# Start-up of the pre-layernorm GAT/GCN/LSTM kernel: finer first input groups, reordered first statistics and an early ScalarE activation

A Trainium2 kernel in raw Bass, reviewed for correctness before it was run.

## The reference

~~~python
import numpy as np
import jax
import jax.numpy as jnp
def _softmax(x, axis=-1):
    return jax.nn.softmax(x, axis=axis)
def _gelu(x):
    return jax.nn.gelu(x, approximate=True)
def _silu(x):
    return jax.nn.silu(x)
def _sigmoid(x):
    return jax.nn.sigmoid(x)
def _layernorm(x, axis=-1, eps=1e-05):
    m = jnp.mean(x, axis=axis, keepdims=True)
    v = jnp.var(x, axis=axis, keepdims=True)
    return (x - m) / jnp.sqrt(v + eps)
def _scatter_add(tgt, idx, src, axis=0):
    return tgt.at[idx].add(src)
def _segment_sum(src, seg, n):
    return jax.ops.segment_sum(src, seg, n)
kernel_name = 'mk_adj_preln_d2_adj_r2_09d77f'
def setup_inputs(seed: int=0):
    np.random.seed(seed)
    _w = jnp.asarray
    def _rec_inputs():
        import jax
        import jax.numpy as jnp
        _gk = jax.random.key(seed)
        x = -0.0002928 + 1 * jax.random.normal(jax.random.fold_in(_gk, 1), (32, 256, 128), jnp.float32)
        _a = jax.random.bernoulli(jax.random.fold_in(_gk, 2), 0.015625, (256, 256))
        _a = jnp.logical_or(_a, jnp.swapaxes(_a, -1, -2))
        _a = jnp.logical_or(_a, jnp.eye(256, dtype=bool))
        _af = _a.astype(jnp.float32)
        adj = _af
        return (x, adj)
    x, adj = _rec_inputs()
    def _L0_gnn_setup():
        import jax, jax.numpy as jnp
        import numpy as np
        ALPHA = 0.2
        key = jax.random.key(seed)
        k1, k2, k3, k4 = jax.random.split(key, 4)
        B, N, Fin, Fout = (8, 1024, 128, 128)
        h = jax.random.normal(k1, (B, N, Fin), dtype=jnp.float32)
        adj = jax.random.randint(k2, (N, N), 0, 2).astype(jnp.float32)
        adj = jnp.maximum(adj, jnp.eye(N, dtype=jnp.float32))
        def xavier(k, shape, gain=1.414):
            fan_in, fan_out = (shape[0], shape[1])
            a = gain * np.sqrt(6.0 / (fan_in + fan_out))
            return jax.random.uniform(k, shape, dtype=jnp.float32, minval=-a, maxval=a)
        W = xavier(k3, (Fin, Fout))
        a = xavier(k4, (2 * Fout, 1))
        return {'h': h, 'adj_matrix': adj, 'W': W, 'a': a}
    _L0_gnn_all = _L0_gnn_setup()
    _L0_gnn_in = {k: v for k, v in _L0_gnn_all.items() if k in ('W', 'a')}
    del _L0_gnn_all
    def _L1_gnn_setup():
        import jax, jax.numpy as jnp
        import numpy as np
        B, T, D, H = (64, 1024, 128, 128)
        MAX_SKIP = 4
        def _lstm_last(Wih, Whh, bih, bhh, xs):
            N, _, Hd = xs.shape
            bias = bih + bhh
            def step(carry, x_t):
                h, c = carry
                g = x_t @ Wih.T + h @ Whh.T + bias
                i, f, gg, o = jnp.split(g, 4, axis=-1)
                c = jax.nn.sigmoid(f) * c + jax.nn.sigmoid(i) * jnp.tanh(gg)
                h = jax.nn.sigmoid(o) * jnp.tanh(c)
                return ((h, c), None)
            init = (jnp.zeros((N, Hd), xs.dtype), jnp.zeros((N, Hd), xs.dtype))
            (h_last, _), _ = jax.lax.scan(step, init, jnp.swapaxes(xs, 0, 1))
            return h_last
        key = jax.random.key(seed)
        ks = jax.random.split(key, 8)
        s = 0.05
        x = jax.random.normal(ks[0], (B, T, D), jnp.float32)
        adj = jax.random.uniform(ks[1], (T, T), jnp.float32) / T
        Wg0 = jax.random.normal(ks[2], (D, H), jnp.float32) * s
        bg0 = jnp.zeros((H,), jnp.float32)
        Wg1 = jax.random.normal(ks[3], (H, H), jnp.float32) * s
        bg1 = jnp.zeros((H,), jnp.float32)
        Wih = jax.random.normal(ks[4], (MAX_SKIP, 4 * H, H), jnp.float32) * s
        Whh = jax.random.normal(ks[5], (MAX_SKIP, 4 * H, H), jnp.float32) * s
        bih = jax.random.normal(ks[6], (MAX_SKIP, 4 * H), jnp.float32) * s
        bhh = jax.random.normal(ks[7], (MAX_SKIP, 4 * H), jnp.float32) * s
        return dict(x=x, adj=adj, Wg0=Wg0, bg0=bg0, Wg1=Wg1, bg1=bg1, Wih=Wih, Whh=Whh, bih=bih, bhh=bhh)
    _L1_gnn_all = _L1_gnn_setup()
    _L1_gnn_in = {k: v for k, v in _L1_gnn_all.items() if k in ('Wg0', 'bg0', 'Wg1', 'bg1', 'Wih', 'Whh', 'bih', 'bhh')}
    del _L1_gnn_all
    return {'x': x, 'adj': adj, 'L0_gnn_W': _L0_gnn_in['W'], 'L0_gnn_a': _L0_gnn_in['a'], 'L1_gnn_Wg0': _L1_gnn_in['Wg0'], 'L1_gnn_bg0': _L1_gnn_in['bg0'], 'L1_gnn_Wg1': _L1_gnn_in['Wg1'], 'L1_gnn_bg1': _L1_gnn_in['bg1'], 'L1_gnn_Wih': _L1_gnn_in['Wih'], 'L1_gnn_Whh': _L1_gnn_in['Whh'], 'L1_gnn_bih': _L1_gnn_in['bih'], 'L1_gnn_bhh': _L1_gnn_in['bhh']}
def reference(x, adj, L0_gnn_W, L0_gnn_a, L1_gnn_Wg0, L1_gnn_bg0, L1_gnn_Wg1, L1_gnn_bg1, L1_gnn_Wih, L1_gnn_Whh, L1_gnn_bih, L1_gnn_bhh):
    import jax
    import jax.numpy as jnp
    def _L0_gnn_ref(h, adj_matrix, W, a):
        import jax, jax.numpy as jnp
        import numpy as np
        ALPHA = 0.2
        Fout = W.shape[1]
        Wh = jnp.einsum('bnf,fo->bno', h, W)
        a1, a2 = (a[:Fout, 0], a[Fout:, 0])
        s1 = Wh @ a1
        s2 = Wh @ a2
        e = s1[:, :, None] + s2[:, None, :]
        e = jnp.where(e >= 0, e, ALPHA * e)
        e = jnp.where(adj_matrix[None] == 0, -jnp.inf, e)
        attention = jax.nn.softmax(e, axis=-1)
        h_prime = jnp.einsum('bij,bjo->bio', attention, Wh)
        return h_prime
    def _L1_gnn_ref(x, adj, Wg0, bg0, Wg1, bg1, Wih, Whh, bih, bhh):
        import jax, jax.numpy as jnp
        import numpy as np
        B, T, D, H = (64, 1024, 128, 128)
        MAX_SKIP = 4
        def _lstm_last(Wih, Whh, bih, bhh, xs):
            N, _, Hd = xs.shape
            bias = bih + bhh
            def step(carry, x_t):
                h, c = carry
                g = x_t @ Wih.T + h @ Whh.T + bias
                i, f, gg, o = jnp.split(g, 4, axis=-1)
                c = jax.nn.sigmoid(f) * c + jax.nn.sigmoid(i) * jnp.tanh(gg)
                h = jax.nn.sigmoid(o) * jnp.tanh(c)
                return ((h, c), None)
            init = (jnp.zeros((N, Hd), xs.dtype), jnp.zeros((N, Hd), xs.dtype))
            (h_last, _), _ = jax.lax.scan(step, init, jnp.swapaxes(xs, 0, 1))
            return h_last
        h = jax.nn.relu(jnp.einsum('ts,bsh->bth', adj, x @ Wg0 + bg0))
        h = jax.nn.relu(jnp.einsum('ts,bsh->bth', adj, h @ Wg1 + bg1))
        Bv, Tv, Hd = h.shape
        for p in range(1, MAX_SKIP + 1):
            nw = Tv // p
            wins = h[:, :nw * p, :].reshape(Bv * nw, p, Hd)
            last = _lstm_last(Wih[p - 1], Whh[p - 1], bih[p - 1], bhh[p - 1], wins)
            idx = jnp.arange(nw) * p + (p - 1)
            h = h.at[:, idx, :].set(last.reshape(Bv, nw, Hd))
        return h
    h = jnp.maximum(_layernorm(x, axis=-1), 0.0)
    x = x + _L0_gnn_ref(h, adj, L0_gnn_W, L0_gnn_a)
    h = jnp.maximum(_layernorm(x, axis=-1), 0.0)
    x = x + _L1_gnn_ref(h, adj, L1_gnn_Wg0, L1_gnn_bg0, L1_gnn_Wg1, L1_gnn_bg1, L1_gnn_Wih, L1_gnn_Whh, L1_gnn_bih, L1_gnn_bhh)
    return x
_drawn_inputs = setup_inputs
def setup_inputs(seed=0):
    import zlib
    import numpy as np
    out = dict(_drawn_inputs(seed))
    spreads = {'L1_gnn_bg0': (0.0, 0.1), 'L1_gnn_bg1': (0.0, 0.289)}
    factors = {'L1_gnn_Whh': 8.0, 'L1_gnn_bih': 3.65, 'L1_gnn_bhh': 3.596}
    for name, (base, spread) in spreads.items():
        noise = np.random.default_rng([zlib.crc32(name.encode()), seed]).standard_normal(out[name].shape)
        drawn = base * np.exp(spread * noise) if base else spread * noise
        out[name] = jnp.asarray(drawn.astype(out[name].dtype))
    for name, factor in factors.items():
        out[name] = (out[name] * factor).astype(out[name].dtype)
    return out
~~~

## The kernel before

This version passed the check below.

Parts that the change does not touch are left out, as marked.

~~~python
import concourse.bass as bass
from concourse import mybir
from contextlib import ExitStack
def preln_gat_gcn_lstm_kernel(
    nc: bass.Bass,
    x: bass.AP,
    adj: bass.AP,
    adj_t: bass.AP,
    w_gat: bass.AP,
    w_gat_t: bass.AP,
    a_gat: bass.AP,
    w_gcn0: bass.AP,
    b_gcn0: bass.AP,
    w_gcn1: bass.AP,
    b_gcn1: bass.AP,
    w_ih_t: bass.AP,
    w_hh_t: bass.AP,
    b_ih_t: bass.AP,
    b_hh_t: bass.AP,
    out: bass.AP,
):
    fp32 = mybir.dt.float32
    fp32r = mybir.dt.float32r
    ALU = mybir.AluOpType
    ACT = mybir.ActivationFunctionType
    B, N, D = x.shape
    P = 128
    assert D == P and N == 2 * P
    TILES = B * N // P
    PAIRS = B // 2
    NODES = B * N
    QUARTER = TILES // 4
    X_GROUPS = [(0, 8), (8, 8)] + [(c * QUARTER, QUARTER) for c in range(1, 4)]
    PN = 2 * N
    EPS = 1e-5
    SLOPE = 0.2
    SLOPE_RATIO = SLOPE / (1.0 - SLOPE)
    MASKED = -1e30
    SKIPS = 4
    GCN_LOADS = 10
    GATES = 4
    I, F, G, O = range(GATES)
    x_v = x.rearrange("b (u p) f -> p (b u) f", p=P)
    out_v = out.rearrange("b (u p) f -> p (b u) f", p=P)
    ctx = ExitStack()
    with ctx:
        def sb(name, shape, dt=fp32):
            return ctx.enter_context(nc.sbuf_tensor(name, shape, dt))
        def sem(name):
            return ctx.enter_context(nc.semaphore(name))
        xs = sb("xs", [P, TILES, D])
        with ExitStack() as first_skips:
            wl_of = [[first_skips.enter_context(nc.sbuf_tensor(f"wl_{part}0", [P, 2, 2, GATES * D], fp32r))]
                     for part in ("hi", "lo")]
        result0 = sb("result0", [P, 2, 8 * N])
        for part, name in zip(wl_of, ("hi", "lo")):
            part.append(sb(f"wl_{name}1", [P, 2, 2, GATES * D], fp32r))
        work = sb("work", [P, 8192])
        s_hi = sb("s_hi", [P, 4, 512], fp32r)
        s_lo = sb("s_lo", [P, 4, 512], fp32r)
        v_norm = sb("v_norm", [P, 4, D])
        with ExitStack() as raw:
            adj_raw = raw.enter_context(nc.sbuf_tensor("adj_raw", [P, 2, N], fp32))
            adjT_raw = raw.enter_context(nc.sbuf_tensor("adjT_raw", [P, 2, N], fp32))
        adjP_hi = sb("adjP_hi", [P, 2, N], fp32r)
        adjP_lo = sb("adjP_lo", [P, 2, N], fp32r)
        adj_neg = sb("adj_neg", [P, 2, N])
        adjT_hi = sb("adjT_hi", [P, 2, N], fp32r)
        adjT_lo = sb("adjT_lo", [P, 2, N], fp32r)
        wext = sb("wext", [P, D + 1])
        wa2 = sb("wa2", [P, P])
        wt = sb("wt", [P, D])
        a12 = sb("a12", [P, 2])
        wg_raw = sb("wg_raw", [P, 2, D])
        wg_hi = sb("wg_hi", [P, 2, D], fp32r)
        wg_lo = sb("wg_lo", [P, 2, D], fp32r)
        b_raw = sb("b_raw", [96, 2, D])
        b_full = sb("b_full", [96, 2, D])
        b0_parts = sb("b0_parts", [96, D], fp32r)
        b1_parts = sb("b1_parts", [64, 4, D], fp32r)
        rs_full = sb("rs_full", [P, N])
        rs_parts = sb("rs_parts", [96, N], fp32r)
        ones = sb("ones", [P, P], fp32r)
        ident = sb("ident", [P, P])
        ident_r = sb("ident_r", [P, P], fp32r)
        bl_raw = sb("bl_raw", [P, 2, SKIPS * GATES])
        bl = sb("bl", [P, SKIPS * GATES])
        stats = sb("stats", [P, 2, TILES, 6])
        shift = sb("shift", [P, 2, TILES])
        scale = sb("scale", [P, 2, TILES])
        ln_a = sb("ln_a", [P, TILES])
        ln_b = sb("ln_b", [P, TILES])
        ln_c = sb("ln_c", [P, TILES])
        half = sb("half", [P, TILES])
        m2 = sb("m2", [P, 4, 4])
        vtop = sb("vtop", [P, 4])
        vneg = sb("vneg", [P, 4])
        negm = sb("negm", [P, 4])
        ebias = sb("ebias", [P, 4, 4])
        rinv = sb("rinv", [P, 4])
        with ExitStack() as early:
            def sb_early(name, shape):
                return early.enter_context(nc.sbuf_tensor(name, shape, fp32))
            hT = sb_early("hT", [P, 512])
# ... lines 105 to 109 left out
        with ExitStack() as parts_end:
            h_lo = parts_end.enter_context(nc.sbuf_tensor("h_lo", [P, NODES], fp32r))
# ... lines 112 to 114 left out
        R_C, R_TC, R_IG, R_H = 4, 5, 6, 7
        RUN = [0, 22, 43]
        RUNS = [22, 21, 21]
        def one_row(r):
            return lw[:, 1, r, :]
        ps = ctx.enter_context(nc.psum_tensor("ps", [P, 8, 512], fp32))
# ... lines 121 to 124 left out
        psA = ps[:, 6:8, 0:2 * (D + 2)]
        x_in = [sem(f"x_in{c}") for c in range(len(X_GROUPS))]
        gat_w_in = sem("gat_w_in")
        wext_in = sem("wext_in")
# ... lines 129 to 131 left out
        lstm_w_in = sem("lstm_w_in")
        ident_ok = sem("ident_ok")
        pool_step = sem("pool_step")
        b_zero = sem("b_zero")
# ... lines 136 to 183 left out
        BESIDE = 4
# ... lines 185 to 201 left out
        ROUNDS = ([(2, 8 * i, 8 * i + 4) for i in range(B // 8)]
                  + [(3, (16 * i, u), (16 * i, u + 1)) for i in range(B // 16) for u in (0, 2)]
                  + [(4, 16 * i, 16 * i + 8) for i in range(B // 16)])
        LAST = 4
# ... lines 206 to 244 left out
        result_of = [result[:, i, :] for result in (result0, result1) for i in range(2)]
        def wl(part, p, m):
            return wl_of[part][(p - 1) // 2][:, (p - 1) % 2, m, :]
        block = ctx.enter_context(nc.Block())
        @block.sync
        def _(sp):
            for (lo, cnt), arrived in zip(X_GROUPS, x_in):
                sp.dma_start(xs[:, lo:lo + cnt, :], x_v[:, lo:lo + cnt, :]).then_inc(arrived, 16)
            sp.dma_start(wraw[:, 0], w_ih_t).then_inc(lstm_w_in, 16)
# ... lines 254 to 259 left out
        def _(pool):
# ... lines 261 to 267 left out
            nc.gpsimd.nop().then_inc(b_zero, 1)
            done(nc.gpsimd.memset(ident[:, :], 0.0))
            nc.gpsimd.affine_select(out=ident[:, :], in_=ident[:, :], compare_op=ALU.not_equal, fill=1.0, base=0,
                                    pattern=[[-1, P]], channel_multiplier=1).then_inc(ident_ok, 1)
            nc.gpsimd.memset(wh[:, :, :, D + 1:D + 2], 1.0)
            nc.gpsimd.memset(ones[:, :].bitcast(fp32), 1.0).then_inc(ones_ok, 1)
            done(nc.gpsimd.memset(half[:, :], -0.5))
            def norm_scale(which, lo, cnt):
                st = stats[:, which, lo:lo + cnt, :]
                me, qe, mo, qo = st[:, :, 1], st[:, :, 2], st[:, :, 4], st[:, :, 5]
                a, b, d = (v[:, 0:cnt] for v in (ln_a, ln_b, ln_c))
                sc, sh = scale[:, which, lo:lo + cnt], shift[:, which, lo:lo + cnt]
                done(nc.gpsimd.tensor_tensor(b, me, mo, ALU.subtract))
                done(nc.gpsimd.tensor_tensor(d, b, b, ALU.mult))
                done(nc.gpsimd.tensor_scalar(d, d, 0.25, EPS, ALU.mult, ALU.add))
                done(nc.gpsimd.tensor_tensor(b, qe, qo, ALU.add))
                done(nc.gpsimd.tensor_scalar(b, b, 1.0 / D, 0.0, ALU.mult, ALU.add))
                done(nc.gpsimd.tensor_tensor(a, b, d, ALU.add))
                done(nc.gpsimd.tensor_tensor(sc, a, half[:, 0:cnt], ALU.pow))
                done(nc.gpsimd.tensor_tensor(b, me, mo, ALU.add))
                done(nc.gpsimd.tensor_scalar(b, b, -0.5, 0.0, ALU.mult, ALU.add))
                nc.gpsimd.tensor_tensor(sh, b, sc, ALU.mult).then_inc(ln_ok, cnt // 4)
                pool.wait_ge(ln_ok, which * PAIRS + (lo + cnt) // 4)
            for lo, cnt in X_GROUPS:
                pool.wait_ge(stats_ok, lo + cnt)
                norm_scale(0, lo, cnt)
            pool.wait_ge(gcn_w_in, GCN_LOADS * 16)
            done(nc.gpsimd.tensor_copy(wg_hi[:, :, :], wg_raw[:, :, :]))
            nc.gpsimd.tensor_tensor(wg_lo[:, :, :], wg_raw[:, :, :], wg_hi[:, :, :].bitcast(fp32), ALU.subtract)
            nc.gpsimd.tensor_copy(ident_r[:, :], ident[:, :])
            nc.gpsimd.tensor_tensor(bl[:, :], bl_raw[:, 0], bl_raw[:, 1], ALU.add)
            done(nc.gpsimd.tensor_copy(b_full[:, :, :].bitcast(fp32r), b_raw[:, :, :]))
            done(nc.gpsimd.tensor_copy(b0_parts[0:32], b_full[0:32, 0]))
            done(nc.gpsimd.tensor_tensor(b0_parts[32:64], b_raw[32:64, 0], b_full[32:64, 0], ALU.subtract))
            done(nc.gpsimd.tensor_copy(b0_parts[64:96], b_full[64:96, 0]))
            for k in range(4):
                done(nc.gpsimd.tensor_copy(b1_parts[0:32, k], b_full[0:32, 1]))
                done(nc.gpsimd.tensor_tensor(b1_parts[32:64, k], b_raw[32:64, 1], b_full[32:64, 1], ALU.subtract))
            nc.gpsimd.nop().then_inc(b_ok, 1)
            pool.wait_ge(adjT_ok, 1)
            for part, placed in ((adjT_hi, adjP_hi), (adjT_lo, adjP_lo)):
                by_t = part[:, :, 0:252].rearrange("p u (a q j) -> p u j q a", q=3, j=4)
                for u in range(2):
                    to = placed[:, u].rearrange("p (j m) -> p j m", j=4)
                    for q in range(3):
                        nc.gpsimd.tensor_copy(to[:, :, RUN[q]:RUN[q] + 21], by_t[:, u, :, q, :].bitcast(fp32))
                ins = nc.gpsimd.tensor_copy(placed.rearrange("p u (j m) -> p u j m", j=4)[:, :, :, 21],
                                            part[:, :, 252:256].bitcast(fp32))
            done(ins)
            nc.gpsimd.nop().then_inc(adjP_ok, 1)
            pool.wait_ge(lstm_w_in, 32)
            for w in range(2):
                for i in range(2):
                    done(nc.gpsimd.tensor_copy(wl_of[0][i][:, :, w], wraw[:, w, 2 * i:2 * i + 2]))
                    ins = nc.gpsimd.tensor_tensor(wl_of[1][i][:, :, w], wraw[:, w, 2 * i:2 * i + 2],
                                                  wl_of[0][i][:, :, w].bitcast(fp32), ALU.subtract)
                ins.then_inc(wl_ok, 1)
                pool.wait_ge(wl_ok, w + 1)
            for c in range(4):
                pool.wait_ge(stats_ok, TILES + (c + 1) * QUARTER)
                norm_scale(1, c * QUARTER, QUARTER)
        @block.scalar
        def _(act):
            act.dma_start(wt[:, :], w_gat_t).then_inc(gat_w_in, 16)
            act.dma_start(a12[:, :], a_gat).then_inc(gat_w_in, 16)
            act.dma_start(wext[:, 0:D], w_gat).then_inc(wext_in, 16)
            act.dma_start(adj_raw[:, :, :], adj.rearrange("(u p) n -> p u n", p=P)).then_inc(adj_in, 16)
            act.dma_start(adjT_raw[:, :, :], adj_t.rearrange("(u p) n -> p u n", p=P)).then_inc(adjT_in, 16)
            act.dma_start(wg_raw[:, 0], w_gcn0).then_inc(gcn_w_in, 16)
            act.dma_start(wg_raw[:, 1], w_gcn1).then_inc(gcn_w_in, 16)
            act.dma_start(bl_raw[:, 0], b_ih_t.rearrange("f s g -> f (s g)")).then_inc(gcn_w_in, 16)
            act.dma_start(bl_raw[:, 1], b_hh_t.rearrange("f s g -> f (s g)")).then_inc(gcn_w_in, 16)
            act.wait_ge(b_zero, 1)
            for l, b in enumerate((b_gcn0, b_gcn1)):
                for r in (0, 32, 64):
                    act.dma_start(b_raw[r:r + 1, l, :], b.rearrange("(o f) -> o f", o=1)).then_inc(gcn_w_in, 16)
            def normalise(which, q, which_tiles, s_v):
                for k in which_tiles:
                    i = q * 4 + k
                    ins = nc.scalar.activation(v_norm[:, k, :],
                                               xs[:, bass.ds(i, 1), :].rearrange("p o f -> p (o f)"), ACT.Relu,
                                               scale=scale[:, which, bass.ds(i, 1)],
                                               bias=shift[:, which, bass.ds(i, 1)])
                ins.then_inc(s_v, 1)
            def first_norm(t, ph, live):
                if live(0):
                    if isinstance(t, int):
                        act.wait_ge(ln_ok, t + 1 if t < 6 else PAIRS)
                    after(act, a_T, t, 0)
                    normalise(0, t, range(4), a_v)
            def early_a(t, ph, live):
                if live(1):
                    act.wait_ge(a_W, t)
                    after(act, a_att, t - 4, 0)
                    nc.scalar.activation(
                        wh[:, (ph - 1) % 4, :, 0:D + 1].rearrange("p (b u) f -> p b u f", b=2),
                        psW.rearrange("p b (u f) -> p b u f", u=2), ACT.Copy).then_inc(a_wh, 1)
                if live(0):
                    act.wait_ge(a_T, t + 1)
                    after(act, a_S, t, 0)
                    nc.scalar.activation(hT[:, :], psT, ACT.Relu).then_inc(a_hT, 1)
                if live(2):
                    m = (ph - 2) % 4
                    act.wait_ge(a_bias, t - 1)
                    after(act, a_PT, t - 5, 0)
                    for k in range(4):
                        ins = nc.scalar.activation(prob[:, m, k], score[:, m, k], ACT.Exp, scale=1.0 - SLOPE,
                                                   bias=ebias[:, m, k:k + 1])
                    ins.then_inc(a_exp, 1)
            def late_a(t, ph, live):
                if live(3):
                    act.wait_ge(a_PT, t - 2)
                    after(act, a_att, t - 3, 0)
                    nc.scalar.activation(pT[:, :, :].rearrange("p k i -> p (k i)"),
                                         psPT.rearrange("p b n -> p (b n)"), ACT.Copy).then_inc(a_pT, 1)
            def phase_a(t, ph, live):
                behind = (t - 1, ph - 1, lambda s: live(s + 1))
                early_a(*behind)
                first_norm(t, ph, live)
                late_a(*behind)
            act.wait_ge(ones_ok, 1)
            def phase_b(t, ph, live):
                if live(6):
                    act.wait_ge(one_cell, t - 5)
                    nc.scalar.activation(one_row(R_TC), one_row(R_C), ACT.Tanh).then_inc(one_act, 1)
                if live(5):
                    for j, g in enumerate((I, G, O)):
                        act.wait_ge(one_gate, t * 3 + (j + 1 - 15))
                        if g == O:
                            after(act, one_h, t - 5, 0)
                        nc.scalar.activation(one_row(g), ps[:, 4 + g, :], ACT.Tanh if g == G else ACT.Sigmoid,
                                             bias=bl[:, g:g + 1]).then_inc(one_act, 1)
                for s in (4, 3, 2, 1):
                    if not live(s):
                        continue
                    act.wait_ge(b_mm[s], t - s + 1)
                    if s == 4:
                        dst = h_hi[:, bass.ds((t - 4) * PN, PN)]
                    else:
                        dst = s_hi[:, s, :]
                        after(act, b_mm[s + 1], t - s, 0)
                    nc.scalar.activation(dst, ps[:, s - 1, :], ACT.Copy if s in (1, 3) else ACT.Relu).then_inc(b_hi[s], 1)
                if live(0):
                    after(act, b_lo[0], t, 0)
                    if isinstance(t, int) and t == 0:
                        act.wait_ge(a_T, PAIRS)
                    act.wait_ge(ln_ok, t + (PAIRS + 1))
                    normalise(1, t, range(4), b_v)
            ticks(act, 5, 4, phase_a, beside=phase_b, lag=1)
            ticks(act, 6, 1, phase_b, first=BESIDE)
            act.wait_ge(wl_ok, 2)
            def cell_tanh(r, k, par):
                cols = cols_of(r, par)
                act.wait_ge(c_cell[par], h_base[r] + k + 1)
                nc.scalar.activation(lw[:, par, R_TC, 0:cols], lw[:, par, R_C, 0:cols], ACT.Tanh
                                     ).then_inc(c_act[par], 1)
            def gate(r, k, par, g):
                p, cols = steps_of(r), cols_of(r, par)
                j = ([I, G, O] if k == 0 else [I, G, F, O]).index(g)
                before = 0 if k == 0 else 3 + 4 * (k - 1)
                act.wait_ge(c_gate[par], gate_base[r] + before + j + 1)
                if k == 0 and g == O and r > 0:
                    act.wait_ge(c_h[par], h_base[r])
                nc.scalar.activation(lw[:, par, g, 0:cols], ps[:, 4 * par + g, 0:cols],
                                     ACT.Tanh if g == G else ACT.Sigmoid,
                                     bias=bl[:, (p - 1) * GATES + g:(p - 1) * GATES + g + 1]
                                     ).then_inc(c_act[par], 1)
            for r in range(len(ROUNDS)):
                p = steps_of(r)
                for g in (I, G, O):
                    gate(r, 0, 0, g)
                cell_tanh(r, 0, 0)
                if r > 0:
                    cell_tanh(r - 1, steps_of(r - 1) - 1, 1)
                else:
                    act.wait_ge(one_h, PAIRS)
                for g in (I, G, O):
                    gate(r, 0, 1, g)
                cell_tanh(r, 0, 1)
                for k in range(1, p):
                    for par in range(2):
                        for g in (I, G, F, O):
                            gate(r, k, par, g)
                        if (k, par) != (p - 1, 1):
                            cell_tanh(r, k, par)
            cell_tanh(len(ROUNDS) - 1, LAST - 1, 1)
            with act.Fori(0, PAIRS // 2) as q:
                act.wait_ge(d_out, q * 2 + 2)
                act.dma_start(out_v[:, bass.ds(q * 8 + 4, 4), :], xs[:, bass.ds(q * 8 + 4, 4), :]).then_inc(stored, 16)
        @block.vector
        def _(dve):
            n = 0
            def done(ins):
                nonlocal n
                n += 1
                ins.then_inc(dve_step, 1)
                dve.wait_ge(dve_step, n)
            def first_statistics(c, part):
                dve.wait_ge(x_in[c], 16)
                for k in range(8):
                    i = X_GROUPS[c][0] + part * 8 + k
                    nc.vector.bn_stats(stats[:, 0, i, :], xs[:, i, :]).then_inc(stats_ok, 1)
            first_statistics(0, 0)
            first_statistics(1, 0)
            dve.wait_ge(wa_ps, 1)
            nc.vector.tensor_scalar(wext[:, D:D + 1], ps[:, 0, 0:1], -1.0, None, ALU.mult)
            nc.vector.tensor_copy(wa2[:, :], ps[:, 0, 1:2].to_broadcast([P, P])).then_inc(wa_ok, 1)
            first_statistics(2, 0)
            dve.wait_ge(adj_in, 16)
            done(nc.vector.tensor_scalar(adj_neg[:, :, :], adj_raw[:, :, :], 0.0, MASKED, ALU.is_equal, ALU.mult))
            def adj_parts():
                dve.wait_ge(adjT_in, 16)
                done(nc.vector.tensor_copy(adjT_hi[:, :, :], adjT_raw[:, :, :]))
                nc.vector.tensor_tensor(adjT_lo[:, :, :], adjT_raw[:, :, :], adjT_hi[:, :, :].bitcast(fp32),
                                        ALU.subtract).then_inc(adjT_ok, 1)
            def row_sum_parts():
                dve.wait_ge(rs_ps, 1)
                nc.vector.tensor_copy(rs_full[:, :].bitcast(fp32r), ps[:, 7, 0:N]).then_inc(rs_full_ok, 1)
                dve.wait_ge(rs_full_ok, 1)
                nc.vector.tensor_copy(rs_parts[0:64], rs_full[0:64])
                nc.vector.tensor_tensor(rs_parts[64:96], ps[64:96, 7, 0:N], rs_full[64:96], ALU.subtract
                                        ).then_inc(rs_ok, 1)
            base = n + 1
            def phase_a(t, ph, live):
                def statistics(k):
                    if live(5):
                        if k == 0:
                            dve.wait_ge(a_x1, (t - 5) * 2 + 2)
                        i = (t - 5) * 4 + k
                        nc.vector.bn_stats(stats[:, 1, bass.ds(i, 1), :].rearrange("p o s -> p (o s)"),
                                           xs[:, bass.ds(i, 1), :].rearrange("p o f -> p (o f)")
                                           ).then_inc(stats_ok, 1)
                for k in range(0):
                    statistics(k)
                def scores(k):
                    b, u, m = k // 2, k % 2, (ph - 1) % 4
                    return nc.vector.tensor_tensor_reduce(
                        out=score[:, m, k], in0=psS[:, b * N:(b + 1) * N], in1=adj_neg[:, u, :],
                        scale=SLOPE_RATIO, scalar=-3e38, op0=ALU.add, op1=ALU.max, accum_out=m2[:, m, k:k + 1])
                def row_maximum(k):
                    m = (ph - 2) % 4
                    minus_a1 = wh[:, m, :, D]
                    if k:
                        dve.wait_ge(dve_step, (t - 2) * 3 + (base + k))
                    if k == 0:
                        nc.vector.scalar_tensor_tensor(vtop[:, :], m2[:, m, :], 1.0 / SLOPE_RATIO, minus_a1, ALU.mult,
                                                       ALU.subtract).then_inc(dve_step, 1)
                    elif k == 1:
                        nc.vector.tensor_scalar(vneg[:, :], vtop[:, :], -SLOPE, None, ALU.mult).then_inc(dve_step, 1)
                    elif k == 2:
                        nc.vector.scalar_tensor_tensor(negm[:, :], vtop[:, :], -1.0, vneg[:, :], ALU.mult,
                                                       ALU.min).then_inc(dve_step, 1)
                    else:
                        nc.vector.tensor_tensor(ebias[:, m, :], negm[:, :], minus_a1, ALU.subtract
                                                ).then_inc(a_bias, 1)
                if live(1):
                    dve.wait_ge(a_S, t)
                for k in range(4):
                    if live(2):
                        row_maximum(k)
                    if live(1):
                        ins = scores(k)
                if live(1):
                    ins.then_inc(a_t, 1)
                for k in range(0, 2):
                    statistics(k)
                if live(1):
                    dve.wait_ge(a_wh, t)
                    dve.wait_ge(a_t, t)
                    for k in range(4):
                        m, b = (ph - 1) % 4, k // 2
                        ins = nc.vector.scalar_tensor_tensor(score[:, m, k], psS[:, b * N:(b + 1) * N],
                                                             wh[:, m, k, D:D + 1], score[:, m, k], ALU.max, ALU.add)
                    ins.then_inc(a_z, 1)
                if live(4):
                    dve.wait_ge(a_att, t - 3)
                    pa = psA.rearrange("p b (u f) -> p b u f", u=2)
                    nc.vector.reciprocal(rinv[:, :].rearrange("p (b u) -> p b u", b=2),
                                         pa[:, :, :, D + 1]).then_inc(a_x1, 1)
                    for k in range(2, 4):
                        statistics(k)
                    dve.wait_ge(a_x1, (t - 4) * 2 + 1)
                    for k in range(4):
                        xt = xs[:, bass.ds((t - 4) * 4 + k, 1), :].rearrange("p o f -> p (o f)")
                        ins = nc.vector.scalar_tensor_tensor(xt, pa[:, k // 2, k % 2, 0:D], rinv[:, k:k + 1], xt,
                                                             ALU.mult, ALU.add)
                    ins.then_inc(a_x1, 1)
                else:
                    for k in range(2, 4):
                        statistics(k)
                if isinstance(t, int) and t == 1:
                    adj_parts()
                if isinstance(t, int) and t == 3:
                    row_sum_parts()
                if isinstance(t, int) and t < 5:
                    first_statistics((t + 5) // 2, (t + 1) % 2)
            def phase_b(t, ph, live):
                if live(6):
                    hi, lo = (h[:, bass.ds((t - 6) * PN, PN)] for h in (h_hi, h_lo))
                    dve.wait_ge(one_act, t * 4 - 20)
                    after(dve, one_lo, t - 6, 0)
                    o, tc = (one_row(n_).rearrange("p (b j m) -> p j b m", b=2, j=4) for n_ in (O, R_TC))
                    to = one_row(R_H).rearrange("p (j m) -> p j m", j=4)
                    for q in range(3):
                        run = slice(RUN[q], RUN[q] + RUNS[q])
                        run2 = slice(2 * RUN[q], 2 * (RUN[q] + RUNS[q]))
                        ins = nc.vector.tensor_tensor(to[:, :, run2].rearrange("p j (a b) -> p j b a", b=2),
                                                      o[:, :, :, run], tc[:, :, :, run], ALU.mult)
                    ins.then_inc(one_h, 1)
                    dve.wait_ge(one_h, t - 5)
                    nc.vector.tensor_copy(hi, one_row(R_H)).then_inc(one_hi, 1)
                if live(5):
                    dve.wait_ge(one_act, t * 4 - 18)
                    nc.vector.tensor_tensor(one_row(R_C), one_row(I), one_row(G), ALU.mult).then_inc(one_cell, 1)
                if live(6):
                    dve.wait_ge(one_hi, t - 5)
                    nc.vector.tensor_tensor(lo, one_row(R_H), hi.bitcast(fp32), ALU.subtract).then_inc(one_lo, 1)
                for s in (4, 3, 2, 1):
                    if not live(s):
                        continue
                    dve.wait_ge(b_hi[s], t - s + 1)
                    if s == 4:
                        hi = h_hi[:, bass.ds((t - 4) * PN, PN)]
                        dst = h_lo[:, bass.ds((t - 4) * PN, PN)]
                    else:
                        hi, dst = s_hi[:, s, :], s_lo[:, s, :]
                        after(dve, b_mm[s + 1], t - s, 0)
                    if s in (1, 3):
                        ins = nc.vector.tensor_tensor(dst, ps[:, s - 1, :], hi.bitcast(fp32), ALU.subtract)
                    else:
                        ins = nc.vector.scalar_tensor_tensor(dst, ps[:, s - 1, :], 0.0, hi.bitcast(fp32), ALU.max,
                                                             ALU.subtract)
                    ins.then_inc(b_lo[s], 1)
                if live(0):
                    v = v_norm[:, :, :].rearrange("p k f -> p (k f)")
                    dve.wait_ge(b_v, t + 1)
                    after(dve, b_mm[1], t, 0)
                    nc.vector.tensor_copy(s_hi[:, 0, :], v).then_inc(b_hi[0], 1)
                    dve.wait_ge(b_hi[0], t + 1)
                    nc.vector.tensor_tensor(s_lo[:, 0, :], v, s_hi[:, 0, :].bitcast(fp32),
                                            ALU.subtract).then_inc(b_lo[0], 1)
            ticks(dve, 5, 4, phase_a, beside=phase_b)
            ticks(dve, 6, 1, phase_b, first=BESIDE)
            def row(r, par, n_):
                return lw[:, par, n_, 0:cols_of(r, par)]
            def acts(r, k, par, n_):
                dve.wait_ge(c_act[par], acts_before(r, k) + n_)
            def places(r, k, par):
                cols = cols_of(r, par)
                if k < steps_of(r) - 1:
                    return s_hi[:, par, 0:cols], s_lo[:, par, 0:cols], lambda v: v[:, 0:cols]
                return (window_cols(h_hi, r, par, k), window_cols(h_lo, r, par, k),
                        lambda v: like_window(v, r, par))
            def part_hi(r, k, par):
                hi, lo, shaped = places(r, k, par)
                acts(r, k, par, GATES if k == 0 else 5)
                nc.vector.tensor_tensor(hi, shaped(lw[:, par, O, :]), shaped(lw[:, par, R_TC, :]), ALU.mult
                                        ).then_inc(c_hi[par], 1)
            def full_h(r, k, par):
                nc.vector.tensor_tensor(row(r, par, R_H), row(r, par, O), row(r, par, R_TC), ALU.mult
                                        ).then_inc(c_h[par], 1)
            def part_lo(r, k, par):
                hi, lo, shaped = places(r, k, par)
                dve.wait_ge(c_hi[par], part_base[r] + k + 1)
                dve.wait_ge(c_h[par], h_base[r] + k + 1)
                nc.vector.tensor_tensor(lo, shaped(lw[:, par, R_H, :]), hi.bitcast(fp32), ALU.subtract
                                        ).then_inc(c_lo[par], 1)
# ... lines 635 to 641 left out
            def result_h(r, par):
                acts(r, LAST - 1, par, 5)
                o, tc = (like_window(lw[:, par, n_, :], r, par) for n_ in (O, R_TC))
                to_result(r, par, LAST - 1, lambda to, part: nc.vector.tensor_tensor(to, part(o), part(tc), ALU.mult)
                          ).then_inc(c_h[par], 1)
            def join(r, k, par):
                hi, lo = (window_cols(h, r, par, k).bitcast(fp32) for h in (h_hi, h_lo))
                to_result(r, par, k, lambda to, part: nc.vector.tensor_tensor(to, part(hi), part(lo), ALU.add))
            def cell(r, k, par):
                c, ig = row(r, par, R_C), row(r, par, R_IG)
# ... lines 652 to 707 left out
        def _(pe):
            pe.wait_ge(gat_w_in, 32)
            nc.tensor.matmul(ps[:, 0, 0:2], wt[:, :], a12[:, :], start=True, stop=True).then_inc(wa_ps, 1)
            pe.wait_ge(ident_ok, 1)
            pe.wait_ge(wa_ok, 1)
            pe.wait_ge(wext_in, 16)
            def adj_row_sums():
                pe.wait_ge(ones_ok, 1)
                pe.wait_ge(adjT_ok, 1)
                for j in range(4):
                    u, part = j % 2, (adjT_hi, adjT_lo)[j // 2]
                    ins = nc.tensor.matmul(ps[:, 7, 0:N], ones[:, :], part[:, u, :], start=(j == 0), stop=(j == 3))
                ins.then_inc(rs_ps, 1)
            def phase_a(t, ph, live):
# ... lines 722 to 734 left out
                if live(0):
                    pe.wait_ge(a_v, t + 1)
                    after(pe, a_hT, t, 0)
                    for k in range(4):
                        ins = nc.tensor.transpose(psT[:, k * P:(k + 1) * P], v_norm[:, k, :], ident[:, :])
                    ins.then_inc(a_T, 1)
                if live(4):
# ... lines 742 to 751 left out
                if live(3):
                    pe.wait_ge(a_exp, t - 2)
                    after(pe, a_pT, t - 3, 0)
                    for k in range(4):
                        b, ui = k // 2, k % 2
                        for uj in range(2):
                            ins = nc.tensor.transpose(psPT[:, b, uj * N + ui * P:uj * N + (ui + 1) * P],
                                                      prob[:, (ph - 3) % 4, k, uj * P:(uj + 1) * P], ident[:, :])
                    ins.then_inc(a_PT, 1)
            def product(dst, w, v, start, stop):
# ... lines 762 to 816 left out
            for r in range(len(ROUNDS)):
# ... lines 818 to 827 left out
                for k in range(p):
                    for par in range(2):
# ... lines 830 to 842 left out
                        if k > 0:
                            pe.wait_ge(c_hi[par], part_base[r] + k)
                            for g in gates:
                                for part in weights(p, 1, g):
                                    nc.tensor.matmul(ps[:, 4 * par + g, 0:cols], part, s_hi[:, par, 0:cols],
                                                     start=False, stop=False)
                            pe.wait_ge(c_lo[par], part_base[r] + k)
# ... lines 850 to 852 left out
            for q in range(PAIRS):
# ... lines 854 to 862 left out
                for k in range(4):
                    c = (4 * (q % 4) + k) * P
                    ins = nc.tensor.transpose(ps[:, q % 4, k * P:(k + 1) * P], result_of[q // 4][:, c:c + P],
                                              ident[:, :])
                ins.then_inc(d_T, 1)
def kernel(x, adj, L0_gnn_W, L0_gnn_a, L1_gnn_Wg0, L1_gnn_bg0, L1_gnn_Wg1, L1_gnn_bg1, L1_gnn_Wih, L1_gnn_Whh,
# ... lines 869 to 884 left out
    for name, a in ins.items():
        arrays[f"in_{name}"] = a
        args.append(nc.dram_tensor(f"in_{name}", a.shape, mybir.dt.from_np(a.dtype), kind="ExternalInput").ap())
    args.append(nc.dram_tensor("result", x.shape, mybir.dt.from_np(x.dtype), kind="ExternalOutput").ap())
# ... lines 889 to 892 left out
~~~

## The change

The change shortens the time before the first pair of graphs enters the pipeline. The first eight-tile load of `x` becomes two loads of four tiles, so statistics, scale and shift for pair 0 can be ready after half the data. The vector engine takes the GAT weight products right after those two groups, then continues with the later ones. ScalarE also runs one tiny Relu on a column of `ident` while it waits, so that the start-up cost of its first activation is paid before real data arrives.

~~~diff
--- before.py
+++ after.py
@@ -29,9 +29,10 @@
     TILES = B * N // P
     PAIRS = B // 2
     NODES = B * N
     QUARTER = TILES // 4
-    X_GROUPS = [(0, 8), (8, 8)] + [(c * QUARTER, QUARTER) for c in range(1, 4)]
+    X_GROUPS = [(0, 4), (4, 4), (8, 8)] + [(c * QUARTER, QUARTER) for c in range(1, 4)]
+    FIRST = 3
     PN = 2 * N
     EPS = 1e-5
     SLOPE = 0.2
     SLOPE_RATIO = SLOPE / (1.0 - SLOPE)
@@ -340,8 +341,10 @@
             act.wait_ge(b_zero, 1)
             for l, b in enumerate((b_gcn0, b_gcn1)):
                 for r in (0, 32, 64):
                     act.dma_start(b_raw[r:r + 1, l, :], b.rearrange("(o f) -> o f", o=1)).then_inc(gcn_w_in, 16)
+            act.wait_ge(ident_ok, 1)
+            nc.scalar.activation(v_norm[:, 0, 0:1], ident[:, 0:1], ACT.Relu)
             def normalise(which, q, which_tiles, s_v):
                 for k in which_tiles:
                     i = q * 4 + k
                     ins = nc.scalar.activation(v_norm[:, k, :],
@@ -461,19 +464,20 @@
                 nonlocal n
                 n += 1
                 ins.then_inc(dve_step, 1)
                 dve.wait_ge(dve_step, n)
-            def first_statistics(c, part):
+            def first_statistics(c, part=0):
                 dve.wait_ge(x_in[c], 16)
-                for k in range(8):
+                for k in range(min(8, X_GROUPS[c][1])):
                     i = X_GROUPS[c][0] + part * 8 + k
                     nc.vector.bn_stats(stats[:, 0, i, :], xs[:, i, :]).then_inc(stats_ok, 1)
-            first_statistics(0, 0)
-            first_statistics(1, 0)
+            first_statistics(0)
+            first_statistics(1)
             dve.wait_ge(wa_ps, 1)
             nc.vector.tensor_scalar(wext[:, D:D + 1], ps[:, 0, 0:1], -1.0, None, ALU.mult)
             nc.vector.tensor_copy(wa2[:, :], ps[:, 0, 1:2].to_broadcast([P, P])).then_inc(wa_ok, 1)
-            first_statistics(2, 0)
+            first_statistics(2)
+            first_statistics(FIRST, 0)
             dve.wait_ge(adj_in, 16)
             done(nc.vector.tensor_scalar(adj_neg[:, :, :], adj_raw[:, :, :], 0.0, MASKED, ALU.is_equal, ALU.mult))
             def adj_parts():
                 dve.wait_ge(adjT_in, 16)
@@ -559,9 +563,9 @@
                     adj_parts()
                 if isinstance(t, int) and t == 3:
                     row_sum_parts()
                 if isinstance(t, int) and t < 5:
-                    first_statistics((t + 5) // 2, (t + 1) % 2)
+                    first_statistics(FIRST + (t + 1) // 2, (t + 1) % 2)
             def phase_b(t, ph, live):
                 if live(6):
                     hi, lo = (h[:, bass.ds((t - 6) * PN, PN)] for h in (h_hi, h_lo))
                     dve.wait_ge(one_act, t * 4 - 20)
~~~

## The check

The check is the build for the chip, then a run in the instruction-level simulator with its race detector on. The run must end, and the outputs must be finite and agree with the reference within bounds. The ways it can end:

A. it passes
B. a data race: two accesses to the same memory (SBUF, PSUM or DRAM) that nothing orders, a PSUM bank conflict among them
C. a semaphore race: a wait that different increments can meet, or an increment or clear that is not ordered with a wait and can change what the wait sees
D. deadlock or hang: instructions wait on each other for ever, whether the build finds the cycle, the simulator stops, or the run times out
E. NaN or inf turns up in an output or on the way
F. wrong values: finite, but they differ from the reference by more than the check allows
G. a read of memory that was never written or still holds another tile's data, or an access out of bounds
H. the build refuses the kernel: no space, an operand or instruction that the hardware rules do not allow, or a check of the builder such as low-precision accumulation
I. the chip stops the program with an error

## The review, before the run

**Input groups and `x_in`.** `X_GROUPS` is now (0,4), (4,4), (8,8), (16,16), (32,16), (48,16), which covers tiles 0 to 63 once. `x_in` is built from `len(X_GROUPS)`, and SP zips the two lists. Each of the six semaphores therefore gets one 16, and `dve.wait_ge(x_in[c], 16)` matches it. One extra semaphore is no concern in the visible code.

**Statistics order on VectorE.** `min(8, X_GROUPS[c][1])` gives 4, 4, 8, 8, 8, 8.
- Before the ticks the calls are c=0 (tiles 0–3), c=1 (4–7), c=2 (8–15) and `first_statistics(FIRST, 0)` (16–23).
- In ticks t=0..4, `FIRST + (t + 1) // 2, (t + 1) % 2` gives (3,1), (4,0), (4,1), (5,0), (5,1). These are tiles 24–31, 32–39, 40–47, 48–55 and 56–63.
- Every tile is done once and in rising order, so a `stats_ok` count still means a prefix of tiles. The total is 64 before the second norm's increments start at t=5.

**`ln_ok`.** GpSimd waits `stats_ok` at 4, 8, 16, 32, 48, 64.
- `cnt // 4` increments are 1, 1, 2, 4, 4, 4. The self-waits `(lo + cnt) // 4` are 1, 2, 4, 8, 12, 16. The totals match, and `PAIRS` is reached.
- ScalarE waits `t + 1` for t<6. Pair 0 needs 1 (tiles 0–3) and pair 1 needs 2 (tiles 4–7). Pairs 2 and 3 are released at 4, pairs 4 and 5 at 8. No wait is met before its tiles are normalised.
- Second-norm counts start from `PAIRS`, so they do not move.
- `ln_a`, `ln_b` and `ln_c` are reused by the next group only after the self-wait.

**Deadlock.** VectorE reaches `dve.wait_ge(wa_ps, 1)` earlier than before. That needs only PE's matmul on `gat_w_in`, fed by ScalarE DMAs issued at the top. ScalarE's new `act.wait_ge(ident_ok, 1)` comes after all its start-up DMAs. GpSimd raises `ident_ok` after `b_zero` and two of its own ops, none of which needs ScalarE. No cycle appears.

**The early activation's input and form.** `ident[:, 0:1]` is complete at `ident_ok`: the memset is `done`, and the increment sits on `affine_select`. Nothing visible writes `ident` later. Relu with default bias and scale is already used for `hT`. The shape is [128,1] on both sides, and the values are 0 and 1, so no NaN can come from it.

**The early activation's output, the least trusted place.** It writes `v_norm[:, 0, 0:1]` with no semaphore, and `normalise(0, 0, ...)` later writes all of `v_norm[:, 0, :]`.
- Both writers are ScalarE. At t=0 the waits between them are `ones_ok` and `ln_ok`, and neither proves that the first write has landed.
- This is a write after a write on one engine. The Trainium skill's PSUM page calls the ScalarE queue strict FIFO, so the later value wins.
- The hazard measured in the skill's VectorE page is read-after-write. ScalarE never reads back the scratch value.
- PE reads `v_norm` after `a_v`, which only the fourth normalising activation raises. The existing code already lets that single increment stand for the three before it, so it covers the earlier write too.
- Against this, the kernel guards some same-engine reuse explicitly, such as `after(dve, one_lo, t-6, 0)` before `R_H` is rewritten. If the detector demands a wait for same-engine overwrites too, this line would be reported as a race.
- PE's accumulating matmuls into one region run without such waits, but they may be treated specially.

**PSUM and numerics.** Bank 0 is read by VectorE behind `wa_ps` and released by `wa_ok`, as before. No arithmetic on results changes. The later phases are untouched.

The counts close exactly. The only open question is how strictly a same-engine overwrite is judged.

A 0.60, B 0.31, C 0.02, D 0.02, E 0.01, F 0.01, G 0.01, H 0.01, I 0.01

Forecast: A

## The result

The version failed with a data race.

~~~text
RaceCondition: Single-core race (core 0)
WRITE(v_norm) without proper synchronization with prior op WRITE(v_norm) which is Activation instruction #16, but this WRITE is only synchronized with Activation instructions through #0.
Prior Instruction I-392 : ACT Activation wait:S[ident_ok]>=1 out=[dt.float32@v_norm_set:[[512, 128], [1, 1]]] in=[dt.float32@ident_set:[[128, 128], [1, 1]], 0, 1, 0] func=ActivationFunctionType.Relu 
Current Instruction I-395 : ACT Activation wait:S[ln_ok]>=1 out=[dt.float32@v_norm_set:[[512, 128], [1, 128]]] in=[dt.float32@xs_set:[[8192, 128], [1, 128]], dt.float32@shift_set:[[128, 128], [1, 1]], dt.float32@scale_set:[[128, 128], [1, 1]], 0] func=ActivationFunctionType.Relu 
~~~

## The repair

A later version passed the same check. Against the failing version:

~~~diff
--- before.py
+++ after.py
@@ -93,18 +93,19 @@
         ln_b = sb("ln_b", [P, TILES])
         ln_c = sb("ln_c", [P, TILES])
         half = sb("half", [P, TILES])
         m2 = sb("m2", [P, 4, 4])
         vtop = sb("vtop", [P, 4])
         vneg = sb("vneg", [P, 4])
         negm = sb("negm", [P, 4])
         ebias = sb("ebias", [P, 4, 4])
         rinv = sb("rinv", [P, 4])
+        warm = sb("warm", [P, 1])
         with ExitStack() as early:
             def sb_early(name, shape):
                 return early.enter_context(nc.sbuf_tensor(name, shape, fp32))
             hT = sb_early("hT", [P, 512])
             score = sb_early("score", [P, 4, 4, N])
             prob = sb_early("prob", [P, 4, 4, N])
             pT = sb_early("pT", [P, 4, N])
             wh = sb_early("wh", [P, 4, 4, D + 2])
         h_hi = sb("h_hi", [P, NODES], fp32r)
@@ -337,19 +338,19 @@
             act.dma_start(wg_raw[:, 0], w_gcn0).then_inc(gcn_w_in, 16)
             act.dma_start(wg_raw[:, 1], w_gcn1).then_inc(gcn_w_in, 16)
             act.dma_start(bl_raw[:, 0], b_ih_t.rearrange("f s g -> f (s g)")).then_inc(gcn_w_in, 16)
             act.dma_start(bl_raw[:, 1], b_hh_t.rearrange("f s g -> f (s g)")).then_inc(gcn_w_in, 16)
             act.wait_ge(b_zero, 1)
             for l, b in enumerate((b_gcn0, b_gcn1)):
                 for r in (0, 32, 64):
                     act.dma_start(b_raw[r:r + 1, l, :], b.rearrange("(o f) -> o f", o=1)).then_inc(gcn_w_in, 16)
             act.wait_ge(ident_ok, 1)
-            nc.scalar.activation(v_norm[:, 0, 0:1], ident[:, 0:1], ACT.Relu)
+            nc.scalar.activation(warm[:, :], ident[:, 0:1], ACT.Relu)
             def normalise(which, q, which_tiles, s_v):
                 for k in which_tiles:
                     i = q * 4 + k
                     ins = nc.scalar.activation(v_norm[:, k, :],
                                                xs[:, bass.ds(i, 1), :].rearrange("p o f -> p (o f)"), ACT.Relu,
                                                scale=scale[:, which, bass.ds(i, 1)],
                                                bias=shift[:, which, bass.ds(i, 1)])
                 ins.then_inc(s_v, 1)
             def first_norm(t, ph, live):
~~~

## Which parts matter

Each of these was run through the same check:

- only the part of the repair at lines 102 to 102 (from `with ExitStack() as early:`) of the failing version: failed with a data race, as before

## Why

**Cause.** The fault is the new line `nc.scalar.activation(v_norm[:, 0, 0:1], ident[:, 0:1], ACT.Relu)`. It writes a column that `normalise(0, 0, ...)` writes again, and it raises no semaphore.

**Order of events on ScalarE.**
1. The start-up DMAs are issued.
2. `act.wait_ge(ident_ok, 1)` passes and the small Relu writes one column of `v_norm[:, 0]`.
3. `act.wait_ge(ones_ok, 1)` passes.
4. In the first tick, `act.wait_ge(ln_ok, t + 1 if t < 6 else PAIRS)` waits for 1.
5. `normalise` with k=0 writes all 128 columns of `v_norm[:, 0, :]`, column 0 included.

None of those waits depends on the small Relu having finished. `ident_ok`, `ones_ok` and `ln_ok` are raised by GpSimd. `ln_ok` follows `stats_ok` from VectorE, which follows `x_in` from SP's loads. Since the Relu carries no `.then_inc`, and no later ScalarE instruction raises one before the overwrite, no wait before the overwrite can show its completion.

The message says the same. The prior write is Activation instruction #16, and the current one is synchronized with Activation instructions only "through #0". The two printed outputs are `[1, 1]` and `[1, 128]` elements of `v_norm_set` per partition, waiting on `ident_ok` and `ln_ok`. Here the checker did not take ScalarE's program order as ordering two overlapping writes.

**Why older writes to `v_norm` pass.** The four activations of one `normalise` call write four different `k` slices. A later call in the first phase follows `after(act, a_T, t, 0)`. PE raises `a_T` after waiting `a_v`, and ScalarE's last normalising activation raises `a_v`. That path goes through a completion of ScalarE's own earlier writes. At the first tick there is no earlier `a_T`, so this path does not cover the new write.

**The repair.** The line that removes the race is `nc.scalar.activation(warm[:, :], ident[:, 0:1], ACT.Relu)`. The output moves to a tile that no other printed line touches, so the overlap is gone. This is a cure rather than a silencing, because there is no longer a second access to order.

`warm = sb("warm", [P, 1])` only supplies the tile. Run alone, it failed with a data race, as before. The redirect without the allocation is not run, and it would name a tile that does not exist.

**What was not at fault.** The repair leaves the regrouped `X_GROUPS`, `FIRST`, the reordered statistics and the wait on `ident_ok` as they were, and the later version passed. So those parts hold under this check.

**Not settled.** An increment on the small Relu with a ScalarE wait before the first normalisation should also order the pair; that is not run. No run removes the new activation alone.

## On a chip

Most likely only the checker objects: the Trainium skill's PSUM page calls the ScalarE queue strict FIFO, and ScalarE waits on `ln_ok` between the two writes. Nothing shown measures two overlapping writes on ScalarE with no semaphore between them. If the first write did land last, column 0 of `v_norm[:, 0]` would hold 1 on partition 0 and 0 elsewhere, and tile 0 would be transposed with a wrong first feature.

## The review in hindsight

The forecast of A was wrong, although the review named the right line, the right pair of writes and the missing semaphore, and gave B 0.31. The step that misled the forecast is "calls the ScalarE queue strict FIFO, so the later value wins." It may hold on the chip, but it does not say what the race detector asks for; the review raised that question and leaned the wrong way.

A second step did not bear on the fault: the single `a_v` increment "covers the earlier write too". That argument orders PE's read. It does nothing for ScalarE's second write, which comes before `a_v` is raised.

The printed code hinted at the stricter rule, without proving it for a write after a write. GpSimd wraps nearly every step of `norm_scale` in `done(...)`, where `b` and `d` are rewritten by one engine, though most of those steps also read the result of the step before. The review itself quoted `after(dve, one_lo, t-6, 0)`, where VectorE waits on its own semaphore, raised by an instruction that reads `R_H`, before rewriting `R_H`. Weighing accumulating matmuls against that was weak, as the review half admitted by saying they may be treated specially.

The counts of `x_in`, `stats_ok` and `ln_ok` were right, and the repaired version bears them out.

## What to carry to other kernels

When a change adds a scratch or warm-up instruction, look up every later writer of its output, those on the same engine included. Under this check, two overlapping ScalarE writes needed a semaphore path from the first one's completion to the second, and program order did not count; the accumulating matmuls of one group on PE, such as those in `adj_row_sums`, pass here without one. An instruction that raises nothing, and is not followed by a later increment on its engine before the overwrite, cannot be on such a path. Here a small tile of its own, which no other printed line reads or writes, removed the overlap.
